# A change to a kernel

A Trainium2 kernel in raw Bass. Each change is traced through the code before it is run; then its result is given, and at the end why.

## The inputs

From the reference program:

~~~python
kernel_name = 'mk_decoder_preln_d2_seqx_r4_838b66'
~~~

The reference program's inputs, by name, type and shape:

~~~text
x: float32 [16, 256, 256]
ctx_768: float32 [16, 120, 192]
L0_attn_in_proj_w: float32 [768, 256]
L0_attn_out_proj_w: float32 [256, 256]
L0_attn_ln_gamma: float32 [256]
L0_attn_ln_beta: float32 [256]
L0_xattn_wq: float32 [256, 256]
L0_xattn_bq: float32 [256]
L0_xattn_wk: float32 [256, 192]
L0_xattn_bk: float32 [256]
L0_xattn_wv: float32 [256, 192]
L0_xattn_bv: float32 [256]
L0_xattn_wo: float32 [256, 256]
L0_xattn_bo: float32 [256]
L0_ffn_kernel: float32 [256, 256]
L0_ffn_bias: float32 [256]
L0_ffn_a: float32 [256, 16]
L0_ffn_b: float32 [16, 256]
L1_attn_q_w: float32 [256, 256]
L1_attn_q_b: float32 [256]
L1_attn_k_w: float32 [256, 256]
L1_attn_k_b: float32 [256]
L1_attn_v_w: float32 [256, 256]
L1_attn_v_b: float32 [256]
L1_attn_o_w: float32 [256, 256]
L1_attn_o_b: float32 [256]
L1_attn_qn_scale: float32 [256]
L1_attn_kn_scale: float32 [256]
L1_xattn_Wq: float32 [256, 256]
L1_xattn_bq: float32 [256]
L1_xattn_Wk: float32 [192, 256]
L1_xattn_bk: float32 [256]
L1_xattn_Wv: float32 [192, 256]
L1_xattn_bv: float32 [256]
L1_ffn_expert_weights: float32 [64, 256, 256]
L1_ffn_hyperplanes: float32 [256, 6]
~~~

## The kernel

This version passes the check below. Parts that the changes do not touch are left out, as marked.

~~~python
from contextlib import ExitStack
import numpy as np
import concourse.bass as bass
from concourse import mybir
ALU = mybir.AluOpType
ACT = mybir.ActivationFunctionType
F32 = mybir.dt.float32
BF16 = mybir.dt.bfloat16
I32 = mybir.dt.int32
AX_X = mybir.AxisListType.X
P = 128
B = 16
S = 256
D = 256
H = 16
HD = D // H
TT = S // P
KT = D // P
SC = 120
C = 192
HH = P // HD
BF_PARTS = 3
PAIRS = [(0, 0), (0, 1), (1, 0), (0, 2), (2, 0), (1, 1)]
STACK = len(PAIRS) * HD
STACK_M = STACK + BF_PARTS
EPS_LN = 1e-5
# ... lines 27 to 29 left out
E_COUNT = 64
CHUNKS = B * TT
W_NAMES = ["in_q", "in_k", "in_v", "in_o", "x_q", "x_k", "x_v", "x_o", "l_q", "l_k", "l_v", "l_o"]
# ... lines 33 to 73 left out
def known(n, *values):
    return isinstance(n, int) and n in values
# ... lines 76 to 79 left out
def tile_stats(dve, passed, link, x, n, st, mv):
# ... lines 81 to 89 left out
    return dve.tensor_copy(mv[:, bass.ds(n * (TT * 2), TT * 2)].rearrange("p (t two) -> p t two", two=2), st[:, :, 6:8])
def norm_factors(pool, own_sem, t, second_eps, factors_ok):
    own = [0]
    def link(i):
# ... lines 94 to 110 stand in the diff
                              t["mv"][:, bass.ds(n * (TT * 2) + tt * 2, 1)], t["factors"][:, which, bass.ds(n * TT + tt, 1)],
                              ALU.subtract, ALU.mult)
    return i
def setup_stage(nc, t, d):
    with ExitStack() as ctx:
        stage_sems = ctx.enter_context(StageSemaphores(nc))
        sem = lambda name: stage_sems.new(name)
# ... lines 118 to 133 left out
        ps = [ctx.enter_context(nc.psum_tensor(f"setup_ps{i}", [P, 2, D], F32)) for i in range(4)]
        w_in = sem("w_in")
        x_in = sem("x_in")
        small_in = sem("small_in")
        ident0 = sem("ident0")
        ident_ok = sem("ident_ok")
# ... lines 140 to 145 stand in the diff
        bias_out = sem("bias_out")
        beta_ok = sem("beta_ok")
# ... lines 148 to 159 left out
        def _(sp):
# ... lines 161 to 165 left out
            sp.dma_start(lora_b[:, :], d["ffn_b"]).then_inc(small_in, 16)
            sp.dma_start(t["hyper"][:, :, :], d["hyper"].rearrange("(t p) f -> p t f", p=P)).then_inc(small_in, 16)
            sp.dma_start(t["c_wq"][:, :, :], d["c_wq"].rearrange("(t p) f -> p t f", p=P)).then_inc(small_in, 16)
            for name in ("c_wk", "c_wv"):
                sp.dma_start(t[name][:, 0, :], d[name][0:P, :]).then_inc(small_in, 16)
                sp.dma_start(t[name][0:C - P, 1, :], d[name][P:C, :]).then_inc(small_in, 16)
            sp.dma_start(t["cos"][:, :], d["cos"]).then_inc(small_in, 16)
            sp.dma_start(t["sin"][:, :], d["sin"]).then_inc(small_in, 16)
            x_v = d["x"].rearrange("b (t p) f -> p (b t) f", p=P)
            for q in range(4):
                n = CHUNKS // 4
                sp.dma_start(t["x"][:, q * n * D:(q + 1) * n * D].rearrange("p (c f) -> p c f", f=D),
                             x_v[:, q * n:(q + 1) * n, :]).then_inc(x_in, 16)
            sp.wait_ge(x_in, 64)
# ... lines 180 to 185 stand in the diff
                act.dma_start(t["row_" + name][0:1, :], d[name].rearrange("(a n) -> a n", a=1)).then_inc(small_in, 16)
            with nc.allow_non_contiguous_dma(reason="a vector of 256 spread over partitions"):
                for j, name in enumerate(("ln_gamma", "ln_beta", "qn", "kn")):
                    act.dma_start(cols[:, j, :], d[name].rearrange("(t p) -> p t", p=P)).then_inc(small_in, 16)
                for name in ("x_bq", "x_bk"):
                    for m in range(KT):
                        act.dma_start(t["col_" + name][:, m:m + 1],
# ... lines 193 to 198 stand in the diff
            pool.memset(ident[:, :], 0.0).then_inc(ident0, 1)
            pool.memset(ident_bf[:, :], 0.0).then_inc(ident0, 1)
            pool.wait_ge(ident0, 2)
# ... lines 202 to 207 stand in the diff
        def _(dve):
            own = [0]
            def link(i):
                own[0] += 1
                i.then_inc(dve_own, 1)
                dve.wait_ge(dve_own, own[0])
            dve.memset(t["ones"][:, :], 1.0).then_inc(ones_ok, 1)
            dve.memset(zeros[:, :], 0.0)
            dve.memset(t["minus_half"][:, :], -0.5)
# ... lines 217 to 238 stand in the diff
            i.then_inc(beta_ok, 1)
            dve.wait_ge(bias_ps, 1)
# ... lines 241 to 247 stand in the diff
                                      ALU.mult).then_inc(scaled, 1)
            for j, name in enumerate(("bc_x_v", "bc_l_q", "bc_l_k", "bc_l_v", "bc_c_v", "bc_x_o", "bc_l_o", "bc_ffn")):
                dve.wait_ge(bcast_ps, j + 1)
                out, in_ = t[name][:, :], ps[j % 2][:, 0, :]
# ... lines 252 to 276 left out
            dve.tensor_copy(lora_aT[:, :, :], ps[2][0:HD, 0, :].rearrange("p (k c) -> p k c", k=KT)).then_inc(aT_ok, 1)
            dve.wait_ge(ab_ps, 1)
            dve.tensor_tensor(t["ffn"][:, :, :], quant[:, :, :], ps[3][:, :, :], ALU.add)
        @block.tensor
        def _(pe):
            ident = t["ident"]
# ... lines 283 to 297 stand in the diff
                    for k in range(KT):
                        pe.matmul(ps[2][:, 0, j * KT + m:j * KT + m + 1], t["wT"][:, j, k, m * P:(m + 1) * P],
# ... lines 300 to 306 left out
            for j, src in enumerate(srcs):
                if j >= 2:
                    pe.wait_ge(bcast_out, j - 1)
                pe.matmul(ps[j % 2][:, 0, :], t["ones"][0:1, :], src, start=True, stop=True).then_inc(bcast_ps, 1)
# ... lines 311 to 318 left out
def attention_stage(nc, t, d, kind):
    cross, sigmoid = kind == "cross", kind == "sigmoid"
    SK = SC if cross else S
    KC = 1 if cross else TT
    KP = SC if cross else P
    NC = 4 * KC
    HB = 512 // SK
    NS = TT * H // HB
# ... lines 327 to 329 left out
    with ExitStack() as ctx:
        pre = kind + "_"
        stage_sems = ctx.enter_context(StageSemaphores(nc))
        sem = lambda name: stage_sems.new(pre + name)
# ... lines 334 to 344 left out
        qstack, kstack, v = t["qstack"], t["kstack"], t["v"]
        if cross:
            cx = sb("cx", [SC, C], F32)
            cxT = sb("cxT", [P, 2, SC], F32)
# ... lines 349 to 354 left out
        else:
# ... lines 356 to 358 left out
            nT = sb("nT", [BF_PARTS * H, S], BF16)
        pre_bank = [ctx.enter_context(nc.psum_tensor(f"{pre}bank{i}", [P, 512], F32)) for i in range(2)]
        sT = [ctx.enter_context(nc.psum_tensor(f"{pre}sT{i}", [P, 4 * S], F32)) for i in range(2)]
        od = [ctx.enter_context(nc.psum_tensor(f"{pre}od{i}", [P, 2, S], F32)) for i in range(2)]
        factors_ok, pool_own = sem("factors_ok"), sem("pool_own")
# ... lines 364 to 368 left out
        zT_ps, zT_ok = sem("zT_ps"), sem("zT_ok")
# ... lines 370 to 375 left out
        v_ps, v_ok = sem("v_ps"), sem("v_ok")
# ... lines 377 to 379 left out
        cx_dma, cx_ps, cx_ok = (sem("cx_dma"), sem("cx_ps"), sem("cx_ok")) if cross else (None,) * 3
        s_ps, max_ok, n_ok = (sem("s_ps"), sem("max_ok"), sem("n_ok")) if not sigmoid else (None,) * 3
# ... lines 382 to 388 stand in the diff
            jobs.update(cx=(2, cx_ok, 1, 1))
        jobs.update(q=(2, rest_ok["q"], 1, 1), k=(2, rest_ok["k"], 1, 1))
        if not sigmoid:
            jobs.update({("s", i): (1, max_ok, NS, i + 1) for i in range(NS)})
# ... lines 393 to 404 left out
        def heads(c):
            half, par = c // KC // 2, c // KC % 2
# ... lines 407 to 409 left out
        def _(sp):
            passed = sem("sp_passed")
            def step(n, parity):
                do_m, do_l = doing(n, 1), doing(n, 2)
# ... lines 414 to 444 left out
                def link(i):
                    own[0] += 1
                    i.then_inc(rope_own, 1)
                    pool.wait_ge(rope_own, l * 4 + own[0])
# ... lines 449 to 474 left out
        def _(act):
# ... lines 476 to 507 left out
            def second_part(l, parity, which):
                act.wait_ge(rest_ok[which], l + 1)
                act.activation(parts[which][parity][1][:, :], rest[which][:, :], ACT.Identity).then_inc(second_ok[which], 1)
            def maxima_rows(m, parity):
# ... lines 512 to 514 left out
                act.activation(nT[:, :], bank("nT")[0:BF_PARTS * H, 0:S // 2].bitcast(BF16), ACT.Identity).then_inc(nT_ok, 1)
                act.wait_ge(nT_ok, m + 1)
                dst = qstack[parity][STACK:STACK_M, :].rearrange("c (h x) -> c h x", h=H)
                act.dma_start(dst, nT[:, :]).then_inc(n_dma, 16)
            if sigmoid:
                plan = {-1: ["z"], 5: ["q first"], 6: ["k first", "q second"], 7: ["k second"]}
# ... lines 521 to 527 stand in the diff
                for c in range(-1, NC):
                    if do_n and c >= 0:
                        exp(n, c)
                    for job in plan.get(c, []):
                        if job == "nT":
                            if do_m:
                                maxima_rows(m, 1 - parity)
                        elif not do_l:
                            continue
                        elif job == "z":
                            transposed_rows(l)
                        elif job == "cx":
                            transposed_context(l)
                        elif job.endswith("first"):
                            first_part(l, parity, job[0])
                        else:
                            second_part(l, parity, job[0])
            over_batches_ahead(act, step)
        @block.vector
        def _(dve):
            passed = sem("dve_passed")
            def rows(l):
# ... lines 550 to 555 stand in the diff
                dve.wait_ge(tokq_ps if j == 0 else tokk_ps, l + 1)
                if not known(l, 0):
                    dve.wait_ge(proj_ps["qk"[j]], l)
                for tt in range(TT):
                    i = dve.scalar_tensor_tensor(tok[j][:, tt * D:(tt + 1) * D], bank("tokq" if j == 0 else "tokk")[:, tt * D:(tt + 1) * D],
                                                 t["factors"][:, 1, bass.ds(l * TT + tt, 1)],
                                                 t["bc_l_q" if j == 0 else "bc_l_k"][:, :], ALU.mult, ALU.add)
                i.then_inc(tok_ok, 1)
            def values(m, parity):
                dve.wait_ge(v_ps, m + 1)
# ... lines 566 to 575 left out
            def left_over(l, parity, which):
                dve.wait_ge(first_ok[which], l + 1)
                if not known(l, 0):
                    dve.wait_ge(parts_ok[which], l)
                w = width[which]
                first = parts[which][parity][0]
                if sigmoid:
                    i = dve.tensor_tensor(rest[which][:, :], bank(which)[:, 0:KT * w], first[:, :], ALU.subtract)
                else:
                    col = t[("col_x_b" if cross else "col_in_") + which]
                    for j in range(KT):
                        i = dve.scalar_tensor_tensor(rest[which][:, j * w:(j + 1) * w], bank(which)[:, j * w:(j + 1) * w],
                                                     col[:, j:j + 1], first[:, j * w:(j + 1) * w], ALU.add, ALU.subtract)
                i.then_inc(rest_ok[which], 1)
            def maxima(m, i):
                dve.wait_ge(s_ps, m * NS + i + 1)
                tt, h0 = i // (NS // TT), i % (NS // TT) * HB
                dve.tensor_reduce(nmax[:, tt, h0:h0 + HB], bank(("s", i))[:, 0:HB * SK].rearrange("p (h k) -> p h k", h=HB),
                                  AX_X, ALU.max, negate=True).then_inc(max_ok, 1)
            def max_parts(m):
                own = [0]
                def link(i):
                    own[0] += 1
                    i.then_inc(parts_own, 1)
                    dve.wait_ge(parts_own, m * 3 + own[0])
                dve.wait_ge(max_ok, (m + 1) * NS)
                if not known(m, 0):
                    dve.wait_ge(nT_ps, m)
                link(dve.tensor_copy(nparts[:, :, 0, :], nmax[:, :, :]))
                link(dve.tensor_tensor(nrest[:, :, :], nmax[:, :, :], nparts[:, :, 0, :], ALU.subtract))
                link(dve.tensor_copy(nparts[:, :, 1, :], nrest[:, :, :]))
                dve.tensor_tensor(nparts[:, :, 2, :], nrest[:, :, :], nparts[:, :, 1, :], ALU.subtract).then_inc(n_ok, 1)
            def normalise(n, half):
                per = 2 if sigmoid else 1
                own = [0]
                def link(i):
                    own[0] += 1
                    i.then_inc(main_own, 1)
                    dve.wait_ge(main_own, n * 2 * per + half * per + own[0])
                dve.wait_ge(pv_ps, n * NC + (half + 1) * NC // 2)
                if not known(n, 0):
                    dve.wait_ge(out_ps, n)
                src = od[half][:, 1, :]
                if sigmoid:
                    link(dve.tensor_scalar(dsum[:, half], src, EPS_RENORM, None, ALU.add))
                    src = dsum[:, half]
                link(dve.reciprocal(rden[:, half], src))
                dve.tensor_tensor(attnT[:, half, :], od[half][:, 0, :], rden[:, half], ALU.mult).then_inc(attn_ok, 1)
# ... lines 624 to 631 left out
                def link(i):
                    own[0] += 1
                    i.then_inc(stats_own, 1)
                    dve.wait_ge(stats_own, n * 3 + own[0])
                dve.wait_ge(res_ok, n + 1)
                link(tile_stats(dve, passed, link, t["x"], n, st, t["mv"]))
            def step(n, parity):
                late, do_n, do_m, do_l = (doing(n, ahead) for ahead in (-1, 0, 1, 2))
                m, l = n + 1, n + 2
                if do_m:
                    values(m, 1 - parity)
                if late:
                    residual(n - 1)
# ... lines 645 to 669 stand in the diff
        @block.tensor
        def _(pe):
            passed = sem("pe_passed")
            ident = t["ident"]
            def prepare(job, n, parity):
# ... lines 675 to 697 left out
                elif job in ("q", "k"):
# ... lines 699 to 703 left out
                    for mt in range(KT):
                        for k in range(KT):
                            src, kp = (cxT, (P, C - P)[k]) if cross and job == "k" else (zT, P)
# ... lines 707 to 748 left out
            def times_values(n, c, parity):
                half, par, hs = heads(c)
# ... lines 751 to 754 left out
                first = c % (NC // 2) == 0
# ... lines 756 to 762 left out
            def project(n):
                pe.wait_ge(attn_ok, TT * (n + 1))
                for tt in range(TT):
                    for k in range(KT):
                        i = pe.matmul(od[0][:, tt, :], attnT[:, k, tt * P:(tt + 1) * P], t["wT"][:, WO, k, :],
                                      start=(k == 0), stop=(k == KT - 1))
                i.then_inc(out_ps, 1)
# ... lines 770 to 781 stand in the diff
            assert planned == order, (planned, order)
            def step(n, parity):
                late, do_n, do_m, do_l = (doing(n, ahead) for ahead in (-1, 0, 1, 2))
# ... lines 785 to 789 left out
                if do_n:
                    pe.wait_ge(stack_dma["q"], (n + 1) * STACKED)
                    pe.wait_ge(stack_dma["k"], (n + 1) * STACKED)
                    pe.wait_ge(v_ok, n + 1)
# ... lines 794 to 805 left out
def linear_stage(nc, t, d):
    with ExitStack() as ctx:
        stage_sems = ctx.enter_context(StageSemaphores(nc))
        sem = lambda name: stage_sems.new("ffn_" + name)
# ... lines 810 to 813 left out
        zT_bank = [ctx.enter_context(nc.psum_tensor(f"ffn_zT_bank{i}", [P, 512], F32)) for i in range(2)]
        out_bank = [ctx.enter_context(nc.psum_tensor(f"ffn_out_bank{i}", [P, 512], F32)) for i in range(2)]
        factors_ok, pool_own, z_ok, zT_ps, zT_ok, out_ps, res_ok, bo_ok, dve_own = map(
            sem, ("factors_ok", "pool_own", "z_ok", "zT_ps", "zT_ok", "out_ps", "res_ok", "bo_ok", "dve_own"))
        block = ctx.enter_context(nc.Block())
        @block.vector
        def _(dve):
            passed = sem("dve_passed")
            def step(n, parity):
                l = n + 2
                own = [0]
                def link(i):
                    own[0] += 1
                    i.then_inc(dve_own, 1)
                    dve.wait_ge(dve_own, n * 3 + own[0])
# ... lines 829 to 834 stand in the diff
                if doing(n, 0):
                    dve.wait_ge(out_ps, n + 1)
                    dve.wait_ge(bo_ok, n + 1)
                    x_n = t["x"][:, at(n)]
                    i = dve.tensor_tensor(x_n, out_bank[parity][:, :], x_n, ALU.add)
                    i.then_inc(res_ok, 1)
                    dve.wait_ge(res_ok, n + 1)
                    link(tile_stats(dve, passed, link, t["x"], n, st, t["mv"]))
# ... lines 843 to 847 left out
            def step(n, parity, main, pre):
                if main:
                    pool.wait_ge(z_ok, n + 1)
                    for tt in range(TT):
                        x_t = t["x"][:, tile_at(n, tt)]
                        i = pool.tensor_tensor(x_t, x_t, t["bc_ffn"][:, :], ALU.add)
                    i.then_inc(bo_ok, 1)
# ... lines 855 to 857 left out
            def step(n, parity, main, pre):
                m = n + 1
                if pre:
                    act.wait_ge(zT_ps, m + 1)
                    if not known(m, 0, 1):
                        act.wait_ge(out_ps, m - 1)
                    act.activation(zT[1 - parity][:, :], zT_bank[1 - parity][:, :], ACT.Identity).then_inc(zT_ok, 1)
# ... lines 865 to 868 left out
            def step(n, parity, main, pre):
                m = n + 1
                if pre:
                    pe.wait_ge(z_ok, m + 1)
                    if not known(m, 0, 1):
                        pe.wait_ge(zT_ok, m - 1)
                    for k in range(KT):
                        for tt in range(TT):
                            i = pe.transpose(zT_bank[1 - parity][:, k * S + tt * P:k * S + (tt + 1) * P],
                                             z[1 - parity][:, tt * D + k * P:tt * D + (k + 1) * P], t["ident"][:, :])
                    i.then_inc(zT_ps, 1)
                if main:
                    pe.wait_ge(zT_ok, n + 1)
                    if not known(n, 0, 1):
                        pe.wait_ge(res_ok, n - 1)
                    for tt in range(TT):
                        for k in range(KT):
                            i = pe.matmul(out_bank[parity][:, tt * D:(tt + 1) * D],
                                          zT[parity][:, k * S + tt * P:k * S + (tt + 1) * P], t["ffn"][:, k, :],
                                          start=(k == 0), stop=(k == KT - 1))
                    i.then_inc(out_ps, 1)
            over_batches(pe, step)
def single_head_stage(nc, t, d):
    SCALE = D ** -0.5
    with ExitStack() as ctx:
        stage_sems = ctx.enter_context(StageSemaphores(nc))
        sem = lambda name: stage_sems.new("one_" + name)
# ... lines 896 to 899 left out
        cx = sb("cx", [SC, C], F32)
        cxT = sb("cxT", [P, 2, SC], F32)
        qT = [sb(f"qT{i}", [P, KT, S], F32) for i in range(2)]
        kT = [sb(f"kT{i}", [P, KT, SC], F32) for i in range(2)]
        v = [sb(f"v{i}", [SC, D], F32) for i in range(2)]
        nmax = sb("nmax", [P, TT], F32)
        nbias = sb("nbias", [P, TT], F32)
        probs = sb("probs", [P, TT, SC], F32)
# ... lines 908 to 914 stand in the diff
        factors_ok, pool_own = map(sem, ("factors_ok", "pool_own"))
        (z_ok, dve_own, main_own, zT_ps, zT_ok, cx_dma, cx_ps, cx_ok, q_ps, q_ok, k_ps, k_ok, v_ps, v_ok, s_ps,
         max_ok, exp_ok, pT_ps, pT_ok, out_ps, res_ok) = map(sem, (
             "z_ok", "dve_own", "main_own", "zT_ps", "zT_ok", "cx_dma", "cx_ps", "cx_ok", "q_ps", "q_ok", "k_ps",
# ... lines 919 to 921 left out
        def _(sp):
            passed = sem("sp_passed")
            def step(n, parity, main, pre):
                m = n + 1
                if pre:
                    if main:
                        sp.wait_ge(cx_ps, m)
                        alone(sp, passed)
                    sp.dma_start(cx[:, :], d["ctx"][bass.ds(m, 1), :, :].rearrange("b s c -> (b s) c")
                                 ).then_inc(cx_dma, 16)
# ... lines 932 to 936 left out
        def _(dve):
            passed = sem("dve_passed")
            def step(n, parity):
                m, l = n + 1, n + 2
                own = [0]
                def link(i):
                    own[0] += 1
                    i.then_inc(dve_own, 1)
                    dve.wait_ge(dve_own, n * 3 + own[0])
                if doing(n, 0):
                    dve.wait_ge(s_ps, n + 1)
# ... lines 948 to 951 left out
                    dve.tensor_scalar(nbias[:, :], nmax[:, :], SCALE, None, ALU.mult).then_inc(max_ok, 1)
                if doing(n, 2):
# ... lines 954 to 959 stand in the diff
                    dve.wait_ge(v_ps, m + 1)
                    if not known(m, 0, 1):
                        dve.wait_ge(out_ps, m - 1)
                    dve.tensor_tensor(v[1 - parity][:, :], pre_bank[0][0:SC, 0:D], t["bc_c_v"][0:SC, :],
                                      ALU.add).then_inc(v_ok, 1)
                if doing(n, 0):
                    dve.wait_ge(exp_ok, n + 1)
# ... lines 967 to 978 left out
        def _(act):
            def step(n, parity, main, pre):
                m = n + 1
                if pre:
# ... lines 983 to 987 left out
                    if main:
                        act.wait_ge(v_ps, m)
                    act.activation(cxT[:, 0, :], pre_bank[1][:, 0:SC], ACT.Identity)
                    act.activation(cxT[0:C - P, 1, :], pre_bank[1][0:C - P, SC:2 * SC], ACT.Identity).then_inc(cx_ok, 1)
                if main:
# ... lines 993 to 996 left out
                    for tt in range(TT):
                        i = act.activation(probs[:, tt, :], s_bank[:, tt * SC:(tt + 1) * SC], ACT.Exp,
                                           bias=nbias[:, tt:tt + 1], scale=SCALE, accum_out=sums[:, tt:tt + 1])
                    i.then_inc(exp_ok, 1)
                if pre:
                    act.wait_ge(q_ps, m + 1)
# ... lines 1003 to 1009 stand in the diff
                    for j in range(KT):
                        i = act.activation(kT[1 - parity][:, j, :], pre_bank[1][:, j * SC:(j + 1) * SC], ACT.Identity,
                                           bias=t["col_c_bk"][:, j:j + 1])
                    i.then_inc(k_ok, 1)
                if main:
# ... lines 1015 to 1017 left out
                    act.activation(pT[:, :], pT_bank[0:SC, 0:S], ACT.Identity).then_inc(pT_ok, 1)
            over_batches(act, step)
        @block.tensor
        def _(pe):
            passed = sem("pe_passed")
# ... lines 1023 to 1038 stand in the diff
                        pe.wait_ge(v_ok, m)
                    for k in range(KT):
# ... lines 1041 to 1044 left out
                    pe.wait_ge(cx_dma, 16 * (m + 1))
                    if main:
# ... lines 1047 to 1056 stand in the diff
                    for j in range(KT):
                        for k, kp in ((0, P), (1, C - P)):
# ... lines 1059 to 1069 stand in the diff
                        pe.wait_ge(pT_ok, n)
# ... lines 1071 to 1076 stand in the diff
                        pe.wait_ge(res_ok, n)
                    for tt in range(TT):
# ... lines 1079 to 1082 left out
def expert_stage(nc, t, d):
    RING = 4
    with ExitStack() as ctx:
        stage_sems = ctx.enter_context(StageSemaphores(nc))
        sem = lambda name: stage_sems.new("moe_" + name)
# ... lines 1088 to 1090 left out
        zT_all = sb("zT_all", [P, B * KT * S], F32)
        zT = [sb(f"zT{i}", [P, KT, P], F32) for i in range(RING)]
        col_sums = sb("col_sums", [P, B * KT * TT], F32)
        emb = sb("emb", [P, KT, B, TT], F32)
        work = sb("work", [CHUNKS, 8, NB], F32)
        one = sb("one", [CHUNKS, 8], F32)
        picked = sb("picked", [CHUNKS, 2], I32)
        picked_row = sb("picked_row", [1, 2 * CHUNKS], I32)
        experts = [sb(f"experts{i}", [P, 2, KT, D], F32) for i in range(RING)]
        both = [sb(f"both{i}", [P, KT, D], F32) for i in range(RING)]
        zT_bank = [ctx.enter_context(nc.psum_tensor(f"moe_zT_bank{i}", [P, 512], F32)) for i in range(2)]
        out_bank = [ctx.enter_context(nc.psum_tensor(f"moe_out_bank{i}", [P, 512], F32)) for i in range(RING)]
        hash_bank = ctx.enter_context(nc.psum_tensor("moe_hash", [P, 512], F32))
        factors_ok, pool_own = map(sem, ("factors_ok", "pool_own"))
# ... lines 1105 to 1108 left out
        w_dma = [w_dma0, w_dma1, w_dma2, w_dma3]
        both_ok = sem("both_ok")
        block = ctx.enter_context(nc.Block())
        def over_chunks(eng, step):
            for slot in range(RING):
                step(0, slot, slot)
# ... lines 1115 to 1134 stand in the diff
            norm_factors(pool, pool_own, t, None, factors_ok)
            pool.wait_ge(zT_ok, B)
            def step(i, c, slot):
                if not known(i, 0):
                    pool.wait_ge(out_ps, c - RING + 1)
                base = i * (RING // TT * KT * S) + (slot // TT) * (KT * S) + (slot % TT) * P
                alone(pool, passed)
                for k in range(KT):
                    j = pool.tensor_copy(zT[slot][:, k, :], zT_all[:, bass.ds(base + k * S, P)])
                j.then_inc(zcopy_ok, 1)
            over_chunks(pool, step)
        @block.vector
        def _(dve):
            passed = sem("dve_passed")
            def step(n, parity, main, pre):
                m = n + 1
# ... lines 1151 to 1171 stand in the diff
            i.then_inc(emb_ok, 1)
            W = lambda j: work[:, j, :]
# ... lines 1174 to 1196 left out
            def chunk(i, c, slot):
                dve.wait_ge(w_dma[slot], i * 32 + 32)
                if not known(i, 0):
                    dve.wait_ge(out_ps, c - RING + 1)
                pair = experts[slot]
                dve.tensor_tensor(both[slot][:, :, :], pair[:, 0], pair[:, 1], ALU.add).then_inc(both_ok, 1)
                if not (known(i, 0) and slot == 0):
                    output(c - 1, (slot - 1) % RING)
            def output(c, slot):
                dve.wait_ge(out_ps, c + 1)
                x_c = t["x"][:, bass.ds(c * D, D)]
                dve.scalar_tensor_tensor(x_c, out_bank[slot][:, 0:D], 0.5, x_c, ALU.mult, ALU.add).then_inc(res_ok, 1)
# ... lines 1209 to 1211 left out
        def _(act):
            def step(n, parity, main, pre):
# ... lines 1214 to 1228 stand in the diff
            passed = sem("pe_passed")
            def step(n, parity, main, pre):
                m = n + 1
                if pre:
                    pe.wait_ge(z_ok, m + 1)
                    if not known(m, 0, 1):
                        pe.wait_ge(zT_ok, m - 1)
                    for k in range(KT):
                        for tt in range(TT):
                            i = pe.transpose(zT_bank[1 - parity][:, k * S + tt * P:k * S + (tt + 1) * P],
                                             z[1 - parity][:, tt * D + k * P:tt * D + (k + 1) * P], t["ident"][:, :])
                    i.then_inc(zT_ps, 1)
# ... lines 1241 to 1256 left out
def decoder_kernel(nc, d):
    with ExitStack() as ctx:
        def sb(name, shape, dt):
            return ctx.enter_context(nc.sbuf_tensor(name, shape, dt))
        t = {"x": sb("x_res", [P, CHUNKS * D], F32),
             "wT": sb("wT", [P, len(W_NAMES), KT, D], F32),
             "ident": sb("ident", [P, P], F32), "ident_bf": sb("ident_bf", [P, P], BF16),
             "ones": sb("ones", [P, P], F32), "head_ones": sb("head_ones", [P, 2, 32], F32),
             "minus_half": sb("minus_half", [P, CHUNKS], F32),
             "mv": sb("mv", [P, CHUNKS * 2], F32), "factors": sb("factors", [P, 4, CHUNKS], F32),
# ... lines 1267 to 1270 left out
             "kstack": [sb(f"kstack{i}", [STACK_M, H * S], BF16) for i in range(2)]}
# ... lines 1272 to 1314 left out
~~~

## The check

Each version is built for the chip and then run in the instruction-level simulator with its race detector on. The run must end, and the outputs must be finite and agree with the reference within bounds. A version can fail by a data race, a semaphore race, a deadlock, NaN or inf, wrong values, a read of memory that it has not written, or a refusal by the build. The simulator fills memory that was never written with NaN and refuses most reads of bytes that still belong to an earlier tile. The race detector takes semaphore waits and drains, with what follows from them, as order. Queue order serves between TensorE's matmuls and transposes, except in the row-tile case below; on another engine it does not order a compute instruction's write after an earlier compute instruction's read, whatever the distance. It also counts as data races, when nothing orders them, two engines on one PSUM bank and 32-partition quadrant, reads included; two matmuls from different row tiles of one tiling mode into one bank and quadrant; and two Pool instructions in which different Q7 cores both read or both write the same 16 partitions, the cores being counted from each operand's start partition. A wait on an engine's compute instruction covers its earlier compute instructions. Most reads of SBUF or PSUM bytes last written under another tensor's name are refused, padding included.

## Change 1, to the kernel above

~~~diff
--- before.py
+++ after.py
@@ -94,17 +94,20 @@
         own[0] += 1
         i.then_inc(own_sem, 1)
         pool.wait_ge(own_sem, own[0])
-    f, var = t["factors"], t["mv"][:, :].rearrange("p (c two) -> p c two", two=2)[:, :, 1]
-    link(pool.tensor_scalar(f[:, 3, :], var, EPS_LN, None, ALU.add))
-    i = pool.tensor_tensor(f[:, 0, :], f[:, 3, :], t["minus_half"][:, :], ALU.pow)
-    if second_eps is not None:
-        link(i)
-        link(pool.tensor_tensor(f[:, 1, :], var, f[:, 0, :], ALU.mult))
-        link(pool.tensor_tensor(f[:, 3, :], f[:, 1, :], f[:, 0, :], ALU.mult))
-        link(pool.tensor_scalar(f[:, 3, :], f[:, 3, :], second_eps, None, ALU.add))
-        link(pool.tensor_tensor(f[:, 1, :], f[:, 3, :], t["minus_half"][:, :], ALU.pow))
-        i = pool.tensor_tensor(f[:, 2, :], f[:, 1, :], f[:, 0, :], ALU.mult)
-    i.then_inc(factors_ok, 1)
+    for lo, hi in ((0, 2 * TT), (2 * TT, CHUNKS)):
+        f = t["factors"][:, :, lo:hi]
+        var = t["mv"][:, 2 * lo:2 * hi].rearrange("p (c two) -> p c two", two=2)[:, :, 1]
+        half = t["minus_half"][:, lo:hi]
+        link(pool.tensor_scalar(f[:, 3], var, EPS_LN, None, ALU.add))
+        i = pool.tensor_tensor(f[:, 0], f[:, 3], half, ALU.pow)
+        if second_eps is not None:
+            link(i)
+            link(pool.tensor_tensor(f[:, 1], var, f[:, 0], ALU.mult))
+            link(pool.tensor_tensor(f[:, 3], f[:, 1], f[:, 0], ALU.mult))
+            link(pool.tensor_scalar(f[:, 3], f[:, 3], second_eps, None, ALU.add))
+            link(pool.tensor_tensor(f[:, 1], f[:, 3], half, ALU.pow))
+            i = pool.tensor_tensor(f[:, 2], f[:, 1], f[:, 0], ALU.mult)
+        i.then_inc(factors_ok, 1)
 def normalise_rows(dve, t, z, n, which=0):
     for tt in range(TT):
         i = dve.tensor_scalar(z[:, tt * D:(tt + 1) * D], t["x"][:, tile_at(n, tt)],
@@ -140,6 +143,7 @@
         ones_ok = sem("ones_ok")
         w_ps = sem("w_ps")
         w_out = sem("w_out")
+        w_out_act = sem("w_out_act")
         bcast_ps = sem("bcast_ps")
         bcast_out = sem("bcast_out")
         bias_ps = sem("bias_ps")
@@ -180,6 +184,7 @@
             sp.wait_ge(small_in, 16 * 29)
         @block.scalar
         def _(act):
+            act.wait_ge(w_in, 16 * len(W_NAMES))
             for j, name in enumerate(("x_bv", "l_bq", "l_bk", "l_bv", "c_bv")):
                 act.dma_start(rows[0:1, j, :], d[name].rearrange("(a n) -> a n", a=1)).then_inc(small_in, 16)
             for name in ("x_bo", "l_bo", "ffn_bias"):
@@ -193,6 +198,12 @@
                                       d[name].rearrange("(m h c) -> m c h", h=HH, c=HD)[m]).then_inc(small_in, 16)
                 for name in ("c_bq", "c_bk"):
                     act.dma_start(t["col_" + name][:, :], d[name].rearrange("(t p) -> p t", p=P)).then_inc(small_in, 16)
+            for j, name in enumerate(W_NAMES):
+                if name[-1] in "vo":
+                    act.wait_ge(w_ps, j + 1)
+                    for k, rows_k in enumerate((P, C - P if name == "x_v" else P)):
+                        i = act.activation(t["wT"][0:rows_k, j, k, :], ps[j % 4][0:rows_k, k, :], ACT.Identity)
+                    i.then_inc(w_out_act, 1)
         @block.gpsimd
         def _(pool):
             ident, ident_bf = t["ident"], t["ident_bf"]
@@ -202,6 +213,11 @@
             for m in (ident, ident_bf):
                 pool.affine_select(out=m[:, :], in_=m[:, :], compare_op=ALU.not_equal, fill=1.0, base=0,
                                    pattern=[[-1, P]], channel_multiplier=1).then_inc(ident_ok, 1)
+            for i, (buf, value) in enumerate(((t["v"][0][:, :, :, :], 0.0), (t["v"][1][:, :, :, :], 0.0),
+                                              (t["kstack"][0][STACK:STACK_M, :], 1.0), (t["kstack"][1][STACK:STACK_M, :], 1.0))):
+                pool.wait_ge(ident_ok, 2 + i)
+                pool.memset(buf, value).then_inc(ident_ok, 1)
+            pool.wait_ge(ident_ok, 6)
             pool.wait_ge(amax_ok, 1)
             pool.partition_all_reduce(amax_all[:, :], amax[:, :], P, bass.bass_isa.ReduceOp.max).then_inc(amax_red, 1)
         @block.vector
@@ -217,22 +233,15 @@
             link(dve.memset(t["head_ones"][:, :, :], 0.0))
             for par in range(2):
                 link(dve.memset(t["head_ones"][:, par, par * HD:(par + 1) * HD], 1.0))
-            for par in range(2):
-                dve.memset(t["v"][par][:, :, :, :], 0.0)
-                dve.memset(t["kstack"][par][STACK:STACK_M, :], 1.0)
             for j, name in enumerate(W_NAMES):
-                dve.wait_ge(w_ps, j + 1)
-                kk = [(0, P), (1, C - P)] if name in ("x_k", "x_v") else [(0, P), (1, P)]
-                for k, rows_k in kk:
-                    out, in_ = t["wT"][0:rows_k, j, k, :], ps[j % 2][0:rows_k, k, :]
-                    if name[-1] in "qk":
-                        out = out.rearrange("p (m c h) -> p m h c", m=KT, c=HD)
-                        in_ = in_.rearrange("p (m h c) -> p m h c", m=KT, c=HD)
+                if name[-1] in "qk":
+                    dve.wait_ge(w_ps, j + 1)
+                    for k, rows_k in enumerate((P, C - P if name == "x_k" else P)):
+                        out = t["wT"][0:rows_k, j, k, :].rearrange("p (m c h) -> p m h c", m=KT, c=HD)
+                        in_ = ps[j % 4][0:rows_k, k, :].rearrange("p (m h c) -> p m h c", m=KT, c=HD)
                         for m in range(KT):
                             i = dve.tensor_copy(out[:, m], in_[:, m])
-                    else:
-                        i = dve.tensor_copy(out, in_)
-                i.then_inc(w_out, 1)
+                    i.then_inc(w_out, 1)
             dve.wait_ge(small_in, 16 * 29)
             for k in range(KT):
                 i = dve.tensor_scalar(beta_bc[:, k, :], zeros[:, :], cols[:, 1, k:k + 1], None, ALU.add)
@@ -241,7 +250,8 @@
             dve.tensor_copy(t["col_in_q"][:, :], ps[2][:, 0, 0:KT])
             dve.tensor_copy(t["col_in_k"][:, :], ps[2][:, 0, KT:2 * KT])
             dve.tensor_copy(t["bc_in_v"][:, :], ps[3][:, 0, :]).then_inc(bias_out, 1)
-            dve.wait_ge(w_out, len(W_NAMES))
+            dve.wait_ge(w_out, len(W_NAMES) // 2)
+            dve.wait_ge(w_out_act, len(W_NAMES) // 2)
             for j, col in ((0, 0), (1, 0), (2, 0), (8, 2), (9, 3)):
                 for k in range(KT):
                     dve.tensor_scalar(t["wT"][:, j, k, :], t["wT"][:, j, k, :], cols[:, col, k:k + 1], None,
@@ -283,15 +293,16 @@
             pe.wait_ge(ident_ok, 2)
             for j, name in enumerate(W_NAMES):
                 pe.wait_ge(w_in, 16 * len(W_NAMES))
-                if j >= 2:
-                    pe.wait_ge(w_out, j - 1)
+                if j >= 4:
+                    pe.wait_ge(w_out if name[-1] in "qk" else w_out_act, (j - 4) // 4 * 2 + j % 2 + 1)
                 kk = [(0, P), (1, C - P)] if name in ("x_k", "x_v") else [(0, P), (1, P)]
                 for k, rows_k in kk:
                     for e in range(2):
-                        i = pe.transpose(ps[j % 2][0:rows_k, k, e * P:(e + 1) * P],
+                        i = pe.transpose(ps[j % 4][0:rows_k, k, e * P:(e + 1) * P],
                                          raw[:, j, e, k * P:k * P + rows_k], ident[:, :])
                 i.then_inc(w_ps, 1)
-            pe.wait_ge(w_out, len(W_NAMES))
+            pe.wait_ge(w_out, len(W_NAMES) // 2)
+            pe.wait_ge(w_out_act, len(W_NAMES) // 2)
             pe.wait_ge(beta_ok, 1)
             for j in range(2):
                 for m in range(KT):
@@ -382,7 +393,7 @@
         nT_ps, nT_ok, n_dma = (sem("nT_ps"), sem("nT_ok"), sem("n_dma")) if not sigmoid else (None,) * 3
         tok_ok, rot_ok, tokq_ps, tokk_ps = (
             (sem("tok_ok"), sem("rot_ok"), sem("tokq_ps"), sem("tokk_ps")) if sigmoid else (None,) * 4)
-        jobs = {"v": (1, v_ok, 1, 1), "z": (2, zT_ok, 1, 1)}
+        jobs = {"z": (2, zT_ok, 1, 1), "v": (1, v_ok, 1, 1)}
         if sigmoid:
             jobs.update(tokq=(2, tok_ok, 2, 1), tokk=(2, tok_ok, 2, 2))
         if cross:
@@ -521,7 +532,7 @@
             elif cross:
                 plan = {-1: ["z", "cx"], 1: ["q first", "k first"], 2: ["q second", "k second"], 3: ["nT"]}
             else:
-                plan = {-1: ["z"], 1: ["q first"], 2: ["k first", "q second"], 3: ["k second"], 7: ["nT"]}
+                plan = {-1: ["z"], 1: ["q first", "k first"], 2: ["q second"], 3: ["k second"], 7: ["nT"]}
             def step(n, parity):
                 do_n, do_m, do_l = doing(n, 0), doing(n, 1), doing(n, 2)
                 m, l = n + 1, n + 2
@@ -550,6 +561,8 @@
                 if known(l, 0):
                     dve.wait_ge(factors_ok, 1)
                 else:
+                    if known(l, 2):
+                        dve.wait_ge(factors_ok, 2)
                     dve.wait_ge(zT_ps, l)
                 normalise_rows(dve, t, z, l, 2 if kind == "self" else 0).then_inc(z_ok, 1)
             def token_major(l, j):
@@ -645,25 +658,27 @@
                 if do_l and sigmoid:
                     token_major(l, 0)
                     token_major(l, 1)
-                if do_l and not sigmoid:
-                    left_over(l, parity, "q")
-                    left_over(l, parity, "k")
                 if doing(n, 3):
                     rows(n + 3)
                 if late:
                     stats(n - 1)
+                if do_l and not sigmoid:
+                    left_over(l, parity, "q")
+                    left_over(l, parity, "k")
                 if do_m and not sigmoid:
                     for i in range(NS // 2):
                         maxima(m, i)
-                if do_n:
+                if do_n and cross:
+                    normalise(n, 0)
+                if do_m and not sigmoid:
+                    for i in range(NS // 2, NS):
+                        maxima(m, i)
+                    max_parts(m)
+                if do_n and not cross:
                     normalise(n, 0)
                 if do_l and sigmoid:
                     left_over(l, parity, "q")
                     left_over(l, parity, "k")
-                if do_m and not sigmoid:
-                    for i in range(NS // 2, NS):
-                        maxima(m, i)
-                    max_parts(m)
                 if do_n:
                     normalise(n, 1)
             over_batches_ahead(dve, step)
@@ -770,12 +785,12 @@
             def group(*numbers):
                 return [("s", i) for i in numbers]
             if sigmoid:
-                plan = {0: (["v", "z"], [], []), 1: ([], ["tokq"], ["tokk"]), 5: ([], ["q"], []), 6: ([], ["k"], [])}
+                plan = {0: (["z", "v"], [], []), 1: ([], ["tokq"], ["tokk"]), 5: ([], ["q"], []), 6: ([], ["k"], [])}
             elif cross:
-                plan = {0: (["v", "z", "cx"], [], []), 1: ([], ["q"], ["k"]), 2: ([], group(0, 1), group(2, 3)),
+                plan = {0: (["z", "v", "cx"], [], []), 1: ([], ["q"], ["k"]), 2: ([], group(0, 1), group(2, 3)),
                         3: ([], group(4, 5), group(6, 7)), 4: ([], [], ["nT"])}
             else:
-                plan = {0: (["v", "z"], [], []), 1: ([], ["q"], ["k"]), 2: ([], [], group(0, 1)),
+                plan = {0: (["z", "v"], [], []), 1: ([], ["q"], ["k"]), 2: ([], [], group(0, 1)),
                         3: ([], group(2, 3), group(4, 5)), 4: ([], group(6, 7), group(8)),
                         5: ([], group(9, 10), group(11, 12)), 6: ([], group(13, 14), group(15)), 7: ([], [], ["nT"])}
             planned = [job for c in range(NC + 1) for jj in plan.get(c, ()) for job in jj]
@@ -829,6 +844,8 @@
                 if doing(n, 2):
                     if known(l, 0):
                         dve.wait_ge(factors_ok, 1)
+                    if known(l, 2):
+                        dve.wait_ge(factors_ok, 2)
                     if not known(l, 0, 1):
                         dve.wait_ge(zT_ps, l - 1)
                     normalise_rows(dve, t, z[parity], l).then_inc(z_ok, 1)
@@ -908,7 +925,7 @@
         sums = sb("sums", [P, TT], F32)
         rden = sb("rden", [P, TT], F32)
         pT = sb("pT", [SC, S], F32)
-        pre_bank = [ctx.enter_context(nc.psum_tensor(f"one_pre{i}", [P, 512], F32)) for i in range(2)]
+        pre_bank = [ctx.enter_context(nc.psum_tensor(f"one_pre{i}", [P, 512], F32)) for i in range(3)]
         s_bank = ctx.enter_context(nc.psum_tensor("one_s_bank", [P, 512], F32))
         pT_bank = ctx.enter_context(nc.psum_tensor("one_pT_bank", [P, 512], F32))
         out_bank = ctx.enter_context(nc.psum_tensor("one_out_bank", [P, 512], F32))
@@ -954,6 +971,8 @@
                     if known(l, 0):
                         dve.wait_ge(factors_ok, 1)
                     else:
+                        if known(l, 2):
+                            dve.wait_ge(factors_ok, 2)
                         dve.wait_ge(zT_ps, l)
                     normalise_rows(dve, t, z, l).then_inc(z_ok, 1)
                 if doing(n, 1):
@@ -1003,7 +1022,7 @@
                     if not known(m, 0, 1):
                         act.wait_ge(s_ps, m - 1)
                     for j in range(KT):
-                        i = act.activation(qT[1 - parity][:, j, :], pre_bank[0][:, j * S:(j + 1) * S], ACT.Identity,
+                        i = act.activation(qT[1 - parity][:, j, :], pre_bank[2][:, j * S:(j + 1) * S], ACT.Identity,
                                            bias=t["col_c_bq"][:, j:j + 1])
                     i.then_inc(q_ok, 1)
                     act.wait_ge(k_ps, m + 1)
@@ -1023,16 +1042,6 @@
             ident = t["ident"]
             def step(n, parity, main, pre):
                 m, par = n + 1, 1 - parity
-                if main:
-                    pe.wait_ge(q_ok, n + 1)
-                    pe.wait_ge(k_ok, n + 1)
-                    if not known(n, 0):
-                        pe.wait_ge(exp_ok, n)
-                    for tt in range(TT):
-                        for k in range(KT):
-                            i = pe.matmul(s_bank[:, tt * SC:(tt + 1) * SC], qT[parity][:, k, tt * P:(tt + 1) * P],
-                                          kT[parity][:, k, :], start=(k == 0), stop=(k == KT - 1))
-                    i.then_inc(s_ps, 1)
                 if pre:
                     pe.wait_ge(z_ok, m + 1)
                     if main:
@@ -1047,10 +1056,23 @@
                         pe.wait_ge(k_ok, m)
                     pe.transpose(pre_bank[1][:, 0:SC], cx[:, 0:P], ident[0:SC, 0:SC])
                     pe.transpose(pre_bank[1][0:C - P, SC:2 * SC], cx[:, P:C], ident[0:SC, 0:SC]).then_inc(cx_ps, 1)
+                if main:
+                    pe.wait_ge(q_ok, n + 1)
+                    pe.wait_ge(k_ok, n + 1)
+                    if not known(n, 0):
+                        pe.wait_ge(exp_ok, n)
+                    for tt in range(TT):
+                        for k in range(KT):
+                            i = pe.matmul(s_bank[:, tt * SC:(tt + 1) * SC], qT[parity][:, k, tt * P:(tt + 1) * P],
+                                          kT[parity][:, k, :], start=(k == 0), stop=(k == KT - 1))
+                    i.then_inc(s_ps, 1)
+                if pre:
                     pe.wait_ge(zT_ok, m + 1)
+                    if main:
+                        pe.wait_ge(q_ok, m)
                     for j in range(KT):
                         for k in range(KT):
-                            i = pe.matmul(pre_bank[0][:, j * S:(j + 1) * S], t["c_wq"][:, k, j * P:(j + 1) * P],
+                            i = pe.matmul(pre_bank[2][:, j * S:(j + 1) * S], t["c_wq"][:, k, j * P:(j + 1) * P],
                                           zT[:, k, :], start=(k == 0), stop=(k == KT - 1))
                     i.then_inc(q_ps, 1)
                     pe.wait_ge(cx_ok, m + 1)
@@ -1059,11 +1081,6 @@
                             i = pe.matmul(pre_bank[1][:, j * SC:(j + 1) * SC], t["c_wk"][0:kp, k, j * P:(j + 1) * P],
                                           cxT[0:kp, k, :], start=(k == 0), stop=(k == 1))
                     i.then_inc(k_ps, 1)
-                    pe.wait_ge(q_ok, m + 1)
-                    for k, kp in ((0, P), (1, C - P)):
-                        i = pe.matmul(pre_bank[0][0:SC, 0:D], cxT[0:kp, k, :], t["c_wv"][0:kp, k, :],
-                                      start=(k == 0), stop=(k == 1))
-                    i.then_inc(v_ps, 1)
                 if main:
                     pe.wait_ge(exp_ok, n + 1)
                     if not known(n, 0):
@@ -1071,6 +1088,12 @@
                     for tt in range(TT):
                         i = pe.transpose(pT_bank[0:SC, tt * P:(tt + 1) * P], probs[:, tt, :], ident[:, :])
                     i.then_inc(pT_ps, 1)
+                if pre:
+                    for k, kp in ((0, P), (1, C - P)):
+                        i = pe.matmul(pre_bank[0][0:SC, 0:D], cxT[0:kp, k, :], t["c_wv"][0:kp, k, :],
+                                      start=(k == 0), stop=(k == 1))
+                    i.then_inc(v_ps, 1)
+                if main:
                     pe.wait_ge(pT_ok, n + 1)
                     pe.wait_ge(v_ok, n + 1)
                     if not known(n, 0):
@@ -1115,20 +1138,19 @@
             with eng.Fori(1, CHUNKS // RING) as i:
                 for slot in range(RING):
                     step(i, i * RING + slot, slot)
+        def load_expert(eng, j, i, c, slot):
+            e = eng.value_load(picked_row[0:1, bass.ds(c * 2 + j, 1)], min_val=0, max_val=E_COUNT - 1)
+            if not known(i, 0):
+                eng.wait_ge(both_ok, c - RING + 1)
+            eng.dma_start(experts[slot][:, j, :, :],
+                          d["experts"][bass.ds(e, 1), :, :].rearrange("e (t p) f -> p (e t) f", p=P)
+                          ).then_inc(w_dma[slot], 16)
         @block.sync
         def _(sp):
             sp.wait_ge(picked_ok, 1)
             sp.dma_start(picked_row[:, :], picked[:, :]).then_inc(picked_dma, 16)
             sp.wait_ge(picked_dma, 16)
-            def step(i, c, slot):
-                for j in range(2):
-                    e = sp.value_load(picked_row[0:1, bass.ds(c * 2 + j, 1)], min_val=0, max_val=E_COUNT - 1)
-                    if not known(i, 0) and j == 0:
-                        sp.wait_ge(both_ok, c - RING + 1)
-                    sp.dma_start(experts[slot][:, j, :, :],
-                                 d["experts"][bass.ds(e, 1), :, :].rearrange("e (t p) f -> p (e t) f", p=P)
-                                 ).then_inc(w_dma[slot], 16)
-            over_chunks(sp, step)
+            over_chunks(sp, lambda i, c, slot: load_expert(sp, 0, i, c, slot))
         @block.gpsimd
         def _(pool):
             passed = sem("pool_passed")
@@ -1151,21 +1173,18 @@
                 if pre:
                     if known(m, 0):
                         dve.wait_ge(factors_ok, 1)
+                    if known(m, 1):
+                        dve.wait_ge(factors_ok, 2)
                     if not known(m, 0, 1):
                         dve.wait_ge(zT_ps, m - 1)
                     normalise_rows(dve, t, z[1 - parity], m).then_inc(z_ok, 1)
-                if main:
-                    dve.wait_ge(zT_ok, n + 1)
-                    dve.tensor_reduce(col_sums[:, bass.ds(n * (KT * TT), KT * TT)],
-                                      zT_all[:, bass.ds(n * (KT * S), KT * S)].rearrange("p (x s) -> p x s", s=P),
-                                      AX_X, ALU.add).then_inc(sum_ok, 1)
             over_batches(dve, step)
             own = [0]
             def link(i):
                 own[0] += 1
                 i.then_inc(hash_own, 1)
                 dve.wait_ge(hash_own, own[0])
-            dve.wait_ge(sum_ok, B)
+            dve.wait_ge(zT_ok, B)
             sums = col_sums[:, :].rearrange("p (b k t) -> p k b t", k=KT, t=TT)
             for k in range(KT):
                 i = dve.tensor_scalar(emb[:, k], sums[:, k], 1.0 / P, None, ALU.mult)
@@ -1214,15 +1233,24 @@
                 m = n + 1
                 if pre:
                     act.wait_ge(zT_ps, m + 1)
-                    act.activation(zT_all[:, bass.ds(m * (KT * S), KT * S)], zT_bank[1 - parity][:, :],
-                                   ACT.Identity).then_inc(zT_ok, 1)
+                    for x in range(KT * TT):
+                        i = act.activation(zT_all[:, bass.ds(m * (KT * S) + x * P, P)], zT_bank[1 - parity][:, x * P:(x + 1) * P],
+                                           ACT.Identity, accum_out=col_sums[:, bass.ds(m * (KT * TT) + x, 1)])
+                    i.then_inc(zT_ok, 1)
             over_batches(act, step)
+            act.wait_ge(picked_dma, 16)
             def chunk(i, c, slot):
+                load_expert(act, 1, i, c, slot)
+                if not known(i, 0):
+                    output(i - 1, c - RING, slot)
+            def output(i, c, slot):
                 act.wait_ge(res_ok, c + 1)
                 seq = i * (RING // TT) + slot // TT
                 act.dma_start(d["out"][bass.ds(seq, 1), (slot % TT) * P:(slot % TT + 1) * P, :].rearrange("b p f -> (b p) f"),
                               t["x"][:, bass.ds(c * D, D)]).then_inc(store, 16)
             over_chunks(act, chunk)
+            for slot in range(RING):
+                output(CHUNKS // RING - 1, CHUNKS - RING + slot, slot)
             act.wait_ge(store, 16 * CHUNKS)
         @block.tensor
         def _(pe):
~~~

### Trace

1. Hunks in order.
- norm_factors: two column ranges, 0:4 and 4:32. `factors_ok` gets two increments.
- setup: new `w_out_act`. ACT waits `w_in` and evacuates the v/o weights, DVE the q/k weights. `ps[j % 4]` replaces `ps[j % 2]`. Pool takes over the `v` and `kstack` memsets on `ident_ok`.
- attention: job order is z, v. The ACT plan has "k first" at 1. DVE order changes, with factor waits.
- linear: a wait at l = 2.
- single head: third `one_pre` bank; scores and v matmuls moved.
- expert: loads split over SP and ACT; `col_sums` comes from `accum_out`; the stores lag by RING.

2. Norm factors. Range one covers batches 0 and 1. `link` raises `own_sem` by one each and waits on the running count, so it carries across ranges. The last instruction of range one is not linked. The next linked wait is on a later Pool instruction and covers it, and the columns are disjoint. Can the increments of `factors_ok` arrive swapped? The second is issued after a linked wait, so 1 always means range one. `half` has 4 or 28 columns, matching `f[:, 3]` and `var`.

3. Who waits for 2? Attention `rows(l)`, linear and single head wait at l = 2, expert at m = 1. `known` needs an integer there. `late = doing(n, -1)` differs at n = 0, which points to n = 0 being unrolled in the ahead driver; `rows(2)` runs at n = -1. For `over_batches`, `known(m, 0, 1)` points to n = 0 being unrolled. The driver lines are left out. `stats(0)` overwrites mv columns 0:4, which Pool read before increment 1. `stats(2)` follows `rows(2)`, hence increment 2.

4. Weight ring. Each ps tensor is 2*256*4 = 2048 bytes, one bank. j = 4 waits `w_out` 0+0+1 = 1 (in_q); j = 5 waits 2; j = 6 waits `w_out_act` 1 (in_v); j = 7 waits 2; j = 8 gives 3 (x_q); j = 11 gives 4 (x_o). All match. DVE reads banks 0 and 1, ACT banks 2 and 3, so the two never share one. After the loop PE waits 6 and 6 before reusing ps[2] and ps[3]. DVE also waits 6 and 6 before scaling in_v. For x_v, ACT copies 64 rows, which PE wrote. ACT may read PSUM and write SBUF.

5. Pool memsets. `ident_ok` is 2 after the selects. Memset i waits 2+i, and the final wait is 6 = 2+4. `kstack` starts at partition 96 while `v` starts at 0, so cores differ, but a wait stands between each pair. PE waits for 2, which only the selects can supply, since memset 0 itself waits for 2. ACT's first wait on `w_in` cannot block: no weight DMA stands in the printed ACT body, and SP does not wait on ACT before its loads.

6. Attention job order. `prepare` for q/k reads `zT` without a parity index, and v(m) runs one batch behind z(l). Can ACT overwrite zT with l before v(m) reads it? Formerly PE placed v before z, so `zT_ps` implied it. Now that order is gone. `transposed_rows` and the v source are in left-out lines. The single-head stage does put an explicit `act.wait_ge(v_ps, m)` before rewriting cxT, although PE order already implied that one. Nothing printed shows the hazard open or closed here. In cross, cx still follows v. If a `v_ps` wait exists, it cannot deadlock: PE issues v right after z, and its bank needs only earlier jobs.

7. Banks. Self: z0, v1, q0, k1, then s. k now waits `v_ok`, which DVE supplies first in the step. Sigmoid: tokq follows z, tokk follows v; both are supplied early. The planned list equals the new jobs order: z, v, then cx or tok, q, k.

8. DVE order in self. `rows(n+3)` waits `zT_ps` n+3, given by z(l) at c = 0. `left_over` comes after `stats(n - 1)` and frees q and k before s0 at c = 2. All maxima precede `normalise(n, 0)`. PE writes od[1] in the second half, so the printed PE lines do not need `attn_ok` before `project`. ACT "k first" at c = 1 matches PE's k in slot three of c = 1, the shape cross already has. `main_own` still counts half 0 then half 1. `max_parts` keeps its `nT_ps` wait.

9. Single head. Printed banks: 3+1+1+1 = 6 of 8. PE at n: z into pre0 after `v_ok` m; cx into pre1 after `k_ok` m; scores; q into pre2 after `zT_ok` m+1 and `q_ok` m; k after `cx_ok`; pT; v into pre0. Does v still need `q_ok`? No, because q left pre0, and `zT_ok` m+1 covers ACT's read there. ACT reads cx, then exps, then q and k: the same order as PE. ACT's cxT rewrite waits `v_ps` m, issued by PE in the previous step. DVE's `v_ps` m+1 needs exp, whose `max_ok` comes earlier in DVE's step. No cycle.

10. Expert sums. For m = 0 ACT writes columns 0..3 with x = k*TT+tt, the old layout. For m = 15 it writes 60..63. `zT_ok` sits on the last activation. DVE waits `zT_ok` B = 16 before reading `col_sums`. The removed DVE wait guarded only its own reduction; PE still waits `zT_ok` m-1.

11. Expert loads. Slot 0, trip 0: 16 from SP plus 16 from ACT give 32. Trip 1 loads wait `both_ok` 1, after DVE's wait for 32, so neither queue can lend its increment early. ACT waits `picked_dma` 16 before reading the row. At c = 4 ACT loads, then waits `res_ok` 1; DVE supplies it in chunk 1, whose loads are already issued. At c = 31 the wait is `res_ok` 28. The tail stores 28..31 with i = 7, seq 14 and 15. Stores total 32, matching `16 * CHUNKS`.

12. Weighing. No printed line shows a fault. The riskiest access is ACT's zT rewrite against v(m) after the z/v swap; the line deciding it is left out. The v matmul into pre0 is closed by `pe.wait_ge(zT_ok, m + 1)`, and the new ring by the `(j - 4) // 4 * 2 + j % 2 + 1` counts. The forecast is a pass; a data race on zT is the alternative.

Verdict before the run: it passes the check (chance of passing: 71 in 100).

### Result

The version passed the check.

## Why change 1 passed

A near version failed with a data race:

~~~text
RaceCondition: Serialization hazard (Pool instruction with Q7 core 6 writing SBUF partitions 96-111 then Pool instruction with Q7 core 0 writing SBUF partitions 96-111): the earlier instruction is Pool instruction #10 and engine Pool is only synchronized with Pool instructions through #6 when the current instruction issues; two Q7 cores both reading, or both writing, the same 16 SBUF partitions at the same time can corrupt data and hang the Pool engine (seen on trn2 hardware). Make the Pool engine wait for the earlier instruction's completion before it issues the current one.
Earlier instruction:
[cut]
~~~

From that version to this one:

~~~diff
--- before.py
+++ after.py
@@ -214,7 +214,9 @@
                 pool.affine_select(out=m[:, :], in_=m[:, :], compare_op=ALU.not_equal, fill=1.0, base=0,
                                    pattern=[[-1, P]], channel_multiplier=1).then_inc(ident_ok, 1)
-            for par in range(2):
-                pool.memset(t["v"][par][:, :, :, :], 0.0)
-                pool.memset(t["kstack"][par][STACK:STACK_M, :], 1.0)
+            for i, (buf, value) in enumerate(((t["v"][0][:, :, :, :], 0.0), (t["v"][1][:, :, :, :], 0.0),
+                                              (t["kstack"][0][STACK:STACK_M, :], 1.0), (t["kstack"][1][STACK:STACK_M, :], 1.0))):
+                pool.wait_ge(ident_ok, 2 + i)
+                pool.memset(buf, value).then_inc(ident_ok, 1)
+            pool.wait_ge(ident_ok, 6)
             pool.wait_ge(amax_ok, 1)
             pool.partition_all_reduce(amax_all[:, :], amax[:, :], P, bass.bass_isa.ReduceOp.max).then_inc(amax_red, 1)
~~~

The place where this could most easily have broken is the setup memsets moved from DVE to Pool. `STACK` is 6 * 16 = 96 and `STACK_M` is 99, so the `kstack` slices start at partition 96, while `t["v"]` starts at 0. With Q7 cores counted from the operand's start partition, core 6 writes partitions 96-111 of a `v` memset and core 0 writes them for a `kstack` memset.

The near version issued these memsets back to back with no wait. Its message names core 6, then core 0, both writing 96-111, with Pool synchronized only through #6 while the earlier instruction is #10. That fits a `v` memset followed by a `kstack` memset, likely the first such pair, since the message does not name the buffers. The two tensors are different; the shared resource is the 16 partitions.

Here `pool.wait_ge(ident_ok, 2 + i)` precedes each memset, and each memset increments `ident_ok`. The two selects give 2, and the memsets wait for 2, 3, 4 and 5. The first `kstack` memset therefore issues after both `v` memsets have completed. `pool.wait_ge(ident_ok, 6)` covers the last one before `partition_all_reduce`.

The deciding rule comes from the message; the Trainium skill's GPSIMD engine reference adds that consecutive Pool instructions are no barrier between cores.

On a chip. No chip run of this version is shown, and a pass in the simulator leaves that open.

The trace in hindsight. The forecast was right. Step 5 decided it: it saw `kstack` at 96 and `v` at 0, concluded that the cores differ, and found a wait between each pair, counting to 6 = 2+4.



Step 6 left open whether ACT can overwrite `zT` before v(m) reads it; the pass shows that the checker met no such race, but the closing line is not printed. Step 12 ranked that doubt above the Pool memsets, where the near version actually failed. Step 3 rested partly on left-out drivers, step 7 on an unprinted bank assignment, and step 8 partly on the left-out lines of `times_values`, where the `od` tensors are written; the half that `heads` computes is printed.

To carry over. When memsets or other writes move to Pool, compare the start partitions of the Pool instructions: if different cores both read or both write the same 16 partitions, look for a completion wait or an explicit drain between them, even when the tensors differ.
